# A change to a kernel

A Trainium2 kernel in raw Bass. Each change is traced through the code before it is run; then its result is given, and at the end why.

## The inputs

The reference program's inputs, by name, type and shape:

~~~text
x: float32 [8, 100, 256]
ctx_1024: float32 [8, 361, 256]
mask_Bx1x1xS2_bk0: bool [8, 1, 1, 361]
L0_xattn_Wq: float32 [256, 256]
L0_xattn_Wk: float32 [256, 256]
L0_xattn_Wv: float32 [256, 256]
L0_xattn_Wo: float32 [256, 256]
L0_xattn_rel_bias: float32 [16, 32]
L0_ffn_w_gate: float32 [768, 256]
L0_ffn_w_up: float32 [768, 256]
L0_ffn_w_down: float32 [256, 768]
~~~

## The kernel

This version passes the check below. Parts that the changes do not touch are left out, as marked.

~~~python
from contextlib import ExitStack
import numpy as np
import concourse.bass as bass
from concourse import mybir
ALU = mybir.AluOpType
ACT = mybir.ActivationFunctionType
AX = mybir.AxisListType
F32 = mybir.dt.float32
F32R = mybir.dt.float32r
BF16 = mybir.dt.bfloat16
I16 = mybir.dt.int16
U16 = mybir.dt.uint16
U8 = mybir.dt.uint8
RMAX = bass.bass_isa.ReduceOp.max
P = 128
B, TQ, TK, DM = 8, 100, 361, 256
H, DK = 16, 16
GH = 4
NG = H // GH
NI = B * NG
NH = NI * GH
KC = DM // P
NT = 3
KT = (TK + NT - 1) // NT
TKE = TK + TK % 2
TKP = NT * KT
HW = 4 * DK
PW = 2 * (HW + DK)
NTOK = B * TQ
HALF = NTOK // 2
FF = 768
FC = FF // P
WBLK = 32
NBLK = FC * DM // WBLK
NREL = TQ + TK - 1
NBUCKET = 32
MASKED = float(2.0 ** 100)
LN_EPS = 1e-5
PRODUCTS = [(0, 0), (0, 1), (1, 0)]
ACT_QMAX = 32767.0
W_QMAX = 7.0
MIN_SCALE = 1e-12
UBITS = 65536.0
ROUND = 1.5 * 2.0 ** 23
FAR_FROM = [8, 12, 16, 23, 32, 46, 64, 91]
def bucket_of(rel):
    dist = abs(rel)
    bucket = dist if dist < 8 else 7 + sum(dist >= d for d in FAR_FROM)
    return bucket + (NBUCKET // 2 if rel > 0 else 0)
def build(nc, x, ctxT, mask, wqT, wkT, wvT, woT, relT, w_gate, w_up, w_down, onehot, hmask, ident, out):
    rel_row = nc.dram_tensor("rel_row", [H, NREL], F32, kind="Internal")
    with ExitStack() as ctx:
        def sb(name, shape, dt=F32):
            return ctx.enter_context(nc.sbuf_tensor(name, shape, dt))
        def sem(name):
            return ctx.enter_context(nc.semaphore(name))
        bank = [ctx.enter_context(nc.psum_tensor(f"bank{n}", [P, 512], F32)) for n in range(8)]
        region_ctx = sb("region_ctx", [P, B * KC * TKP])
        region_bias = sb("region_bias", [P, H * TK])
        region_v = sb("region_v", [P, NI * NT * GH * DK])
        region_ffw = sb("region_ffw", [P, 3 * FC * DM])
        region_w = sb("region_w", [P, 3 * KC * DM])
# ... lines 63 to 66 left out
        x_sb = sb("x_sb", [TQ, B, DM])
# ... lines 68 to 70 left out
        ident_sb = sb("ident_sb", [P, P])
# ... lines 72 to 77 left out
        ffw = region_ffw[:].rearrange("p (m n) -> p m n", m=3)
# ... lines 79 to 81 left out
        xn = region_x[0:TQ, :].rearrange("p (b d) -> p b d", b=B)
# ... lines 83 to 93 left out
        attnT = region_xT[:].rearrange("p (s n) -> p s n", s=NI // 2)
        stats = sb("stats", [TQ, B, 6])
        mv = sb("mv", [TQ, B, 2])
        veps = sb("veps", [TQ, B])
        rstd = sb("rstd", [TQ, B])
# ... lines 99 to 102 left out
        part = sb("part", [P, 5, 2 * FC])
        amax = sb("amax", [P, 5])
        gmax = sb("gmax", [P, 5])
        scl = sb("scl", [P, 5, 4])
        unit = sb("unit", [P, 2])
        wT = region_k[:, 0:6 * FC * DM].rearrange("p (m s n) -> p m s n", m=3, s=2)
        xq = region_q[:, 0:2 * KC * NTOK].rearrange("p (s k n) -> p s k n", s=2, k=KC)
        oq = [t[:, 0:FC * NTOK].rearrange("p (k n) -> p k n", k=FC) for t in (region_q, region_k)]
        gate, up = (t[:, 0:FC * NTOK].rearrange("p (c n) -> p c n", c=FC) for t in (region_ctx, region_bias))
        g_int, u_int = (region_v[:, m * FC * NTOK // 2:(m + 1) * FC * NTOK // 2].bitcast(I16).rearrange("p (c n) -> p c n", c=FC)
                        for m in range(2))
        s_int = region_ffw[:, 0:FC * NTOK // 2].bitcast(U16).rearrange("p (c n) -> p c n", c=FC)
        x_int = region_ffw[:, FC * NTOK // 2:(FC + KC) * NTOK // 2].bitcast(I16).rearrange("p (c n) -> p c n", c=KC)
# ... lines 116 to 119 left out
        ln_var, ln_rstd, xn_done = sem("ln_var"), sem("ln_rstd"), sem("xn_done")
# ... lines 121 to 126 left out
        pt_ready = sem("pt_ready")
        o_ready, rsum_done, attn_done = sem("o_ready"), sem("rsum_done"), sem("attn_done")
        tail_pe, tail_act, tail_dve = sem("tail_pe"), sem("tail_act"), sem("tail_dve")
        amax_ready, gmax_ready, scale_ready = sem("amax_ready"), sem("gmax_ready"), sem("scale_ready")
        sig_ready, sint_ready = sem("sig_ready"), sem("sint_ready")
        XT_BEFORE, Q_BEFORE = 3, 4
        def of_batch(b):
            return [("k", b, m) for m in range(KC)] + [("v", b, t) for t in range(NT)]
# ... lines 135 to 141 left out
        def on_dve(n):
            return jobs[n][0] in ("q", "k")
        def dve_after(n):
            return sum(on_dve(m) for m in range(n + 1))
        def bank_free(eng, n):
            if n >= 8:
                eng.wait_ge(act_evac, n - 7)
                if on_dve(n - 8):
                    eng.wait_ge(dve_evac, dve_after(n - 8))
        first_job, last_job = {}, {}
        for n, (kind, _, _) in enumerate(jobs):
# ... lines 153 to 155 left out
        P_WO, P_XT, P_GU = 9 + B // 2, 9 + B, 9 + B + 4 * FC
        A_GU = 9 + B // 2
        T_RES = 9 + B // 2
        T_XT = T_RES + 1
        T_O = T_XT + 1
        T_OUT = T_O
        FILLS = 7
        SCALES_AFTER, ROUND_AFTER = (2, 3, 4), (4, 5, 6)
        block = ctx.enter_context(nc.Block())
        @block.sync
        def _(sp):
            sp.dma_start(onehot_sb[:], onehot).then_inc(loaded["const"], 16)
            sp.dma_start(rel_sb[:], relT).then_inc(loaded["const"], 16)
            sp.dma_start(wk_sb, wkT.rearrange("(c p) m -> p c m", p=P)).then_inc(loaded["wk"], 16)
            for b in range(B):
                sp.dma_start(ctxT_sb[:, b], ctxT[:, b]).then_inc(ctx_loaded[b], 16)
            sp.wait_ge(act_evac, first_job["rel"] + 1)
            sp.dma_start(rel_row.ap(), relrow_sb[:]).then_inc(relrow_stored, 16)
            sp.wait_ge(relrow_stored, 16)
            window = bass.AP(rel_row, 0, [[1, TQ], [NREL, H], [1, TK]])
            sp.dma_start(bias_sb[:], window).then_inc(bias_loaded, 16)
            for c in range(B // 2):
                sp.wait_ge(tail_dve, T_OUT + c + 1)
                sp.dma_start(out[:, 2 * c:2 * c + 2, :], x_sb[:, 2 * c:2 * c + 2, :]).then_inc(out_stored, 16)
            sp.wait_ge(out_stored, 16 * (B // 2))
        @block.gpsimd
        def _(pool):
            steps = [0]
            def link(ins):
                steps[0] += 1
                ins.then_inc(pool_step, 1)
                pool.wait_ge(pool_step, steps[0])
            pool.dma_start(mask_u8, mask.rearrange("b n -> (b n)").partition_broadcast(TQ)).then_inc(loaded["mask"], 16)
            nc.gpsimd.memset(mhalf[:], -0.5).then_inc(fill_done, 1)
            nc.gpsimd.memset(kst[:, :, TK:].bitcast(F32), 0.0).then_inc(fill_done, 1)
            nc.gpsimd.memset(amax[:], 0.0).then_inc(fill_done, 1)
            def rsqrt_of_var(n):
                pool.wait_ge(ln_var, n)
                link(nc.gpsimd.tensor_scalar(veps[:], mv[:, :, 1], LN_EPS, None, ALU.add))
                nc.gpsimd.tensor_tensor(rstd[:], veps[:], mhalf[:], ALU.pow).then_inc(ln_rstd, 1)
            rsqrt_of_var(1)
            pool.wait_ge(loaded["mask"], 16)
            nc.gpsimd.tensor_scalar(mask_add[:].rearrange("p b n -> p (b n)"), mask_u8, -1.0, MASKED,
                                    ALU.add, ALU.mult).then_inc(mask_done, 1)
            def prepare(b, g, i):
                u = g % 2
                pool.wait_ge(loaded["const"], 64)
                if not (isinstance(i, int) and i < 2):
                    pool.wait_ge(scores_ready, i * GH - GH)
                nc.gpsimd.tensor_tensor(
                    qm[:, u, 0], qh[:, bass.ds(i, 1), :].bitcast(F32).to_broadcast([P, GH, TQ]),
                    hmask_sb[:].unsqueeze(2).to_broadcast([P, GH, TQ]), ALU.mult).then_inc(qm_high, 1)
                pool.wait_ge(mask_done, 1)
                if not (isinstance(i, int) and i < 2):
                    pool.wait_ge(z_done, i * GH - GH)
                nc.gpsimd.tensor_tensor(
                    mbias[:, u], bias_sb[:, g * GH:(g + 1) * GH, :],
                    mask_add[:, bass.ds(b, 1), :].to_broadcast([TQ, GH, TK]), ALU.add).then_inc(bias_ready, 1)
            def blocks(m):
                return ffw[:, m, :].rearrange("p (n k) -> p n k", k=WBLK)
            for m in range(3):
                pool.wait_ge(winv_done, m + 1)
                nc.gpsimd.tensor_tensor(blocks(m), blocks(m), winv[:, m, :].unsqueeze(2).to_broadcast([P, NBLK, WBLK]),
                                        ALU.mult).then_inc(wdiv_done, 1)
            for m in range(3):
                pool.wait_ge(wround_done, m + 1)
                nc.gpsimd.tensor_tensor(blocks(m), blocks(m), wscale[:, m, :].unsqueeze(2).to_broadcast([P, NBLK, WBLK]),
                                        ALU.mult).then_inc(ffw_done, 1)
            pool.wait_ge(job_done, last_job["xT"] + 1)
            pairs = v_st[:].rearrange("p u t a w -> p (u t a) w")
            for at, n, value in ((0, 2 * DK, 0.0), (2 * DK, DK, 1.0), (3 * DK, HW, 0.0), (HW + 3 * DK, DK, 1.0)):
                nc.gpsimd.memset(pairs[:, :, at:at + n], value).then_inc(fill_done, 1)
            pool.wait_ge(act_evac, last_job["q"] + 1)
            pool.wait_ge(dve_evac, dve_after(last_job["q"]))
            pool.wait_ge(bias_loaded, 16)
            pool.wait_ge(job_done, half_used)
            for g in range(NG):
                prepare(0, g, g)
            with nc.gpsimd.Fori(1, B) as b:
                for g in range(NG):
                    prepare(b, g, b * NG + g)
            rsqrt_of_var(2)
            for n in range(5):
                pool.wait_ge(amax_ready, n + 1)
                nc.gpsimd.partition_all_reduce(gmax[:, n:n + 1], amax[:, n:n + 1], P, RMAX).then_inc(gmax_ready, 1)
        @block.tensor
        def _(pe):
# ... lines 243 to 305 left out
            def two_steps(p, last):
                static = isinstance(p, int)
                for j in range(8):
                    if not (last and j + 3 >= 8):
                        m = p * 8 + (j + 3)
                        jj = (j + 3) % 8
                        scores(None, jj, m, p * 2 + (j + 3) // GH, static and m < 4)
                    n = p * 8 + j
                    bk = bank[4 + j % 2]
                    pe.wait_ge(prob_ready, n + 1)
                    if not (static and n < 2):
                        pe.wait_ge(pt_ready, n - 1)
                    for t in range(NT):
                        mm = nc.tensor.transpose(bk[0:KT, t * TQ:(t + 1) * TQ], prob[:, j % 4, t * KT:(t + 1) * KT],
                                                 ident_sb[0:TQ, 0:TQ])
                    mm.then_inc(t_ready, 1)
                    if j > 0:
                        weigh(p, j - 1)
                    elif not (static and p == 0):
                        weigh(p - 1, 7)
# ... lines 326 to 334 left out
            pe.wait_ge(ffw_done, 3)
            pe.wait_ge(z_done, NH)
            pe.wait_ge(pt_ready, NH)
            pe.wait_ge(attn_done, NI)
            for r in range(9):
                m, c = r // 3, r % 3
                if r >= 8:
                    pe.wait_ge(tail_dve, r - 7)
                for j in range(4):
                    t = 4 * c + j
                    at = (t % FC) * DM + (t // FC) * P if m < 2 else (t % KC) * FF + (t // KC) * P
                    mm = nc.tensor.transpose(bank[r % 8][:, j * P:(j + 1) * P], ffw[:, m, at:at + P], ident_sb[:])
                mm.then_inc(tail_pe, 1)
            pe.wait_ge(loaded["wo"], 16)
            pe.wait_ge(tail_dve, 9)
            for c in range(B // 2):
                for j in range(2):
                    for k in range(KC):
                        mm = nc.tensor.matmul(bank[4 + c][0:TQ, j * DM:(j + 1) * DM], attnT[:, (2 * c + j) * KC + k, :],
                                              wo_sb[:, k, :], start=(k == 0), stop=(k == KC - 1))
                mm.then_inc(tail_pe, 1)
            for c in range(B // 2):
                pe.wait_ge(xn_done, B // 2 + c + 1)
# ... lines 358 to 361 left out
                mm.then_inc(tail_pe, 1)
            pe.wait_ge(tail_dve, T_XT)
            for r in range(4 * FC):
                m, fc, hf = r // (2 * FC), r // 2 % FC, r % 2
                pe.wait_ge(tail_act, A_GU + max(r - 7, 0))
# ... lines 367 to 371 left out
                mm.then_inc(tail_pe, 1)
            pe.wait_ge(tail_act, A_GU + 4 * FC)
            for c in range(B // 2):
                pe.wait_ge(tail_dve, T_O)
                for j in range(2):
                    for k in range(FC):
                        for ws, xs in PRODUCTS:
                            mm = nc.tensor.matmul(bank[c][0:TQ, j * DM:(j + 1) * DM], oq[xs][:, k, (2 * c + j) * TQ:(2 * c + j + 1) * TQ],
                                                  wT[:, 2, ws, k * DM:(k + 1) * DM], start=(k == 0 and (ws, xs) == PRODUCTS[0]),
                                                  stop=(k == FC - 1 and (ws, xs) == PRODUCTS[-1]))
                mm.then_inc(tail_pe, 1)
        @block.scalar
        def _(act):
            act.dma_start(x_sb[:], x).then_inc(loaded["x"], 16)
            act.dma_start(ident_sb[:], ident).then_inc(loaded["const"], 16)
            act.dma_start(hmask_sb[:], hmask).then_inc(loaded["const"], 16)
            act.dma_start(wv_sb[:], wvT.rearrange("(c p) m -> p c m", p=P)).then_inc(loaded["wv"], 16)
            act.dma_start(wq_sb, wqT.rearrange("(c p) g m -> p c g m", p=P)).then_inc(loaded["wq"], 16)
# ... lines 390 to 422 left out
            def exponent(p, j, m):
                act.wait_ge(z_done, m + 1)
                nc.scalar.activation(prob[:, j % 4, 0:TK], prob[:, j % 4, 0:TK], ACT.Exp, bias=nmax[:, j % 4:j % 4 + 1],
                                     scale=-1.0).then_inc(prob_ready, 1)
            def two_steps(p, last):
                for j in range(8):
                    n = p * 8 + j
                    if not (last and j == 7):
                        exponent(p, (j + 1) % 8, n + 1)
                    act.wait_ge(t_ready, n + 1)
                    if not (isinstance(n, int) and n < 4):
                        act.wait_ge(o_ready, n - 3)
                    nc.scalar.copy(pT[:, j % 4, :], bank[4 + j % 2][0:KT, 0:NT * TQ]).then_inc(pt_ready, 1)
                    if j == 1:
                        stage_values(p * 2 + 1, 1)
                    if j == 5 and not last:
                        stage_values(p * 2 + 2, 0)
# ... lines 440 to 447 left out
            for r in range(9):
                act.wait_ge(tail_pe, r + 1)
                nc.scalar.copy(wT[:, r // 3, 0, r % 3 * 512:(r % 3 + 1) * 512], bank[r % 8][:]).then_inc(tail_act, 1)
            act.wait_ge(tail_pe, P_XT)
            act.wait_ge(scale_ready, 1)
            for c in range(B // 2):
                nc.scalar.activation(x_int[:, :, 2 * c * TQ:2 * (c + 1) * TQ],
                                     bank[c][:, 0:4 * TQ].rearrange("p (k n) -> p k n", k=KC),
                                     ACT.Copy, scale=scl[:, 0, 2:3]).then_inc(tail_act, 1)
            def gate_up(r):
                m, fc, hf = r // (2 * FC), r // 2 % FC, r % 2
                act.wait_ge(tail_pe, P_XT + r + 1)
                nc.scalar.copy((gate, up)[m][:, fc, hf * HALF:(hf + 1) * HALF], bank[r % 8][:, 0:HALF]).then_inc(tail_act, 1)
            for r in range(4 * FC):
                gate_up(r)
            act.wait_ge(scale_ready, 2)
            for fc in range(FC):
                act.wait_ge(sint_ready, fc + 1)
                nc.scalar.activation(gate[:, fc, :], g_int[:, fc, :], ACT.Sigmoid,
                                     scale=scl[:, 1, 1:2]).then_inc(sig_ready, 1)
        @block.vector
        def _(dve):
            steps = [0]
            def link(ins):
                steps[0] += 1
                ins.then_inc(dve_step, 1)
                dve.wait_ge(dve_step, steps[0])
            def variance(rep):
                for b in range(B):
                    if rep:
                        if b % 2 == 0:
                            dve.wait_ge(tail_pe, 9 + b // 2 + 1)
                            link(nc.vector.tensor_tensor(x_sb[:, b:b + 2, :], bank[4 + b // 2][0:TQ, :].rearrange("p (j d) -> p j d", j=2),
                                                         x_sb[:, b:b + 2, :], ALU.add))
                            dve.sem_inc(tail_dve, 1)
                    ins = nc.vector.bn_stats(stats[:, b, :], x_sb[:, b, :])
                link(ins)
                for b in range(B):
                    ins = nc.vector.bn_aggr(mv[:, b, :], stats[:, b, :])
                ins.then_inc(ln_var, 1)
            def normalize_tokens(rep):
                dve.wait_ge(ln_rstd, rep + 1)
                for b in range(B):
                    ins = nc.vector.tensor_scalar(xn[:, b, :], x_sb[:, b, :], mv[:, b, 0:1], rstd[:, b:b + 1],
                                                  ALU.subtract, ALU.mult)
                    if b % 2 == 1:
                        ins.then_inc(xn_done, 1)
            def weight_scales(m):
                link(nc.vector.tensor_reduce(wmax[:, m, :], ffw[:, m, :].rearrange("p (n k) -> p n k", k=WBLK), AX.X, ALU.max,
                                             apply_absolute_value=True))
                link(nc.vector.tensor_scalar(wscale[:, m, :], wmax[:, m, :], 1.0 / W_QMAX, MIN_SCALE, ALU.mult, ALU.max))
                nc.vector.reciprocal(winv[:, m, :], wscale[:, m, :]).then_inc(winv_done, 1)
            def round_weights(m):
                dve.wait_ge(wdiv_done, m + 1)
                link(nc.vector.tensor_scalar(ffw[:, m, :], ffw[:, m, :], ROUND, -ROUND, ALU.add, ALU.add))
                nc.vector.tensor_scalar(ffw[:, m, :], ffw[:, m, :], W_QMAX, -W_QMAX - 1.0, ALU.min, ALU.max).then_inc(wround_done, 1)
            dve.wait_ge(loaded["x"], 16)
            variance(0)
            for n, (kind, a, c) in enumerate(jobs):
                if not on_dve(n):
                    continue
                bk = bank[n % 8]
                dve.wait_ge(act_evac, n + 1)
                if kind == "q":
                    part_of = [t[:].rearrange("p (b g) q -> p b g q", g=NG)[:, c * B // 2:(c + 1) * B // 2, a, :] for t in (qh, ql)]
# ... lines 513 to 520 left out
                if (kind, c) == ("k", KC - 1):
                    if a == 0:
                        normalize_tokens(0)
                    if a in SCALES_AFTER:
                        dve.wait_ge(loaded["ffw"], 48)
                        weight_scales(SCALES_AFTER.index(a))
                    if a in ROUND_AFTER:
# ... lines 528 to 547 left out
            def normalize(i, u, s):
                dve.wait_ge(o_ready, i * GH + GH)
                o = bank[6 + u]
                nc.vector.reciprocal(rsum[:, u, :], o[:, 0:TQ]).then_inc(rsum_done, 1)
                dve.wait_ge(rsum_done, i + 1)
                for pair in range(2):
                    values, sums = pair * HW, pair * HW + 2 * DK
                    rows = (2 * u + pair) * 2 * DK
                    ins = nc.vector.tensor_tensor(
                        attnT[rows:rows + 2 * DK, bass.ds(s, 1), :].rearrange("p a n -> p (a n)"), o[values:values + 2 * DK, 0:TQ],
                        rsum[sums:sums + 2 * DK, u, :], ALU.mult)
                ins.then_inc(attn_done, 1)
            def two_steps(p, last):
                for j in range(8):
                    if not (last and j + 2 >= 8):
                        biased((j + 2) % 8, p * 8 + j + 2, p * 2 + (j + 2) // GH)
                    if j == 1 and not (isinstance(p, int) and p == 0):
                        normalize(p * 2 - 1, 1, p - 1)
                    if j == 5:
                        normalize(p * 2, 0, p)
                    if j % GH == 2 and not last:
                        mask_low(p * 2 + 2 + j // GH, j // GH)
# ... lines 570 to 581 left out
            for r in range(9):
                dve.wait_ge(tail_act, r + 1)
                wcols = slice(r % 3 * 512, (r % 3 + 1) * 512)
                nc.vector.tensor_tensor(wT[:, r // 3, 1, wcols], bank[r % 8][:], wT[:, r // 3, 0, wcols].bitcast(F32),
                                        ALU.subtract).then_inc(tail_dve, 1)
            variance(1)
            normalize_tokens(1)
            def scale_of(n, s_in):
                t, s, inv, f = (scl[:, n, c:c + 1] for c in range(4))
                dve.wait_ge(gmax_ready, n + 1)
                if s_in is None:
                    link(nc.vector.tensor_scalar(s, gmax[:, n:n + 1], 1.0 / ACT_QMAX, MIN_SCALE, ALU.mult, ALU.max))
                    nc.vector.reciprocal(inv, s).then_inc(scale_ready, 1)
                    return
                link(nc.vector.tensor_scalar(t, gmax[:, n:n + 1], s_in, 1.0 / ACT_QMAX, ALU.mult, ALU.mult))
                link(nc.vector.tensor_scalar(s, t, MIN_SCALE, None, ALU.max))
                link(nc.vector.reciprocal(inv, s))
                link(nc.vector.tensor_tensor(f, inv, s_in, ALU.mult))
                dve.sem_inc(scale_ready, 1)
            dve.wait_ge(xn_done, B)
            nc.vector.tensor_reduce(amax[0:TQ, 0:1], xn[:], AX.XY, ALU.max, apply_absolute_value=True).then_inc(amax_ready, 1)
            scale_of(0, None)
            dve.wait_ge(tail_act, A_GU)
            link(nc.vector.tensor_copy(xq[:, 0], x_int[:]))
            nc.vector.tensor_tensor(xq[:, 1], x_int[:], xq[:, 0].bitcast(F32), ALU.subtract).then_inc(tail_dve, 1)
            def maxima(n, m):
                for r in range(2 * FC):
                    dve.wait_ge(tail_act, A_GU + m * 2 * FC + r + 1)
                    ins = nc.vector.tensor_reduce(part[:, n, r:r + 1], (gate, up)[m][:, r // 2, r % 2 * HALF:(r % 2 + 1) * HALF],
                                                  AX.X, ALU.max, apply_absolute_value=True)
                link(ins)
                nc.vector.tensor_reduce(amax[:, n:n + 1], part[:, n, 0:2 * FC], AX.X, ALU.max).then_inc(amax_ready, 1)
            maxima(1, 0)
            scale_of(1, scl[:, 0, 1:2])
            for fc in range(FC):
                nc.vector.tensor_scalar(g_int[:, fc, :], gate[:, fc, :], scl[:, 1, 3:4], None, ALU.mult).then_inc(sint_ready, 1)
            maxima(2, 1)
            scale_of(2, scl[:, 0, 1:2])
            for fc in range(FC):
                nc.vector.tensor_scalar(u_int[:, fc, :], up[:, fc, :], scl[:, 2, 3:4], None, ALU.mult)
            for fc in range(FC):
                dve.wait_ge(sig_ready, fc + 1)
                link(nc.vector.tensor_scalar(s_int[:, fc, :], gate[:, fc, :], UBITS, None, ALU.mult))
                link(nc.vector.tensor_tensor(gate[:, fc, :], g_int[:, fc, :], s_int[:, fc, :], ALU.mult))
                ins = nc.vector.tensor_reduce(part[:, 3, fc:fc + 1], gate[:, fc, :], AX.X, ALU.max, apply_absolute_value=True)
            link(ins)
            nc.vector.tensor_reduce(amax[:, 3:4], part[:, 3, 0:FC], AX.X, ALU.max).then_inc(amax_ready, 1)
            unit = scl[:, 0, 3:4]
            link(nc.vector.tensor_scalar(unit, scl[:, 1, 1:2], 1.0 / UBITS, None, ALU.mult))
            scale_of(3, unit)
            for fc in range(FC):
                link(nc.vector.tensor_scalar(g_int[:, fc, :], gate[:, fc, :], scl[:, 3, 3:4], None, ALU.mult))
                link(nc.vector.tensor_tensor(up[:, fc, :], g_int[:, fc, :], u_int[:, fc, :], ALU.mult))
                ins = nc.vector.tensor_reduce(part[:, 4, fc:fc + 1], up[:, fc, :], AX.X, ALU.max, apply_absolute_value=True)
            link(ins)
            nc.vector.tensor_reduce(amax[:, 4:5], part[:, 4, 0:FC], AX.X, ALU.max).then_inc(amax_ready, 1)
            unit = scl[:, 0, 0:1]
            link(nc.vector.tensor_tensor(unit, scl[:, 3, 1:2], scl[:, 2, 1:2], ALU.mult))
            scale_of(4, unit)
            for fc in range(FC):
                link(nc.vector.tensor_scalar(g_int[:, fc, :], up[:, fc, :], scl[:, 4, 3:4], None, ALU.mult))
                link(nc.vector.tensor_copy(oq[0][:, fc, :], g_int[:, fc, :]))
                ins = nc.vector.tensor_tensor(oq[1][:, fc, :], g_int[:, fc, :], oq[0][:, fc, :].bitcast(F32), ALU.subtract)
            ins.then_inc(tail_dve, 1)
            for c in range(B // 2):
                dve.wait_ge(tail_pe, P_GU + c + 1)
                nc.vector.scalar_tensor_tensor(
                    out=x_sb[:, 2 * c:2 * c + 2, :].rearrange("p j d -> p (j d)"), in0=bank[c][0:TQ, :],
                    scalar=scl[0:TQ, 4, 1:2], in1=x_sb[:, 2 * c:2 * c + 2, :].rearrange("p j d -> p (j d)"),
                    op0=ALU.mult, op1=ALU.add).then_inc(tail_dve, 1)
def kernel(x, ctx_1024, mask_Bx1x1xS2_bk0, L0_xattn_Wq, L0_xattn_Wk, L0_xattn_Wv, L0_xattn_Wo, L0_xattn_rel_bias,
# ... lines 653 to 680 left out
    for name, a in layout.items():
        a = np.ascontiguousarray(a)
        arrays[f"in_{name}"] = a
        args.append(nc.dram_tensor(f"in_{name}", a.shape, mybir.dt.from_np(a.dtype), kind="ExternalInput").ap())
    out = nc.dram_tensor("out_y", (TQ, B, DM), F32, kind="ExternalOutput").ap()
# ... lines 686 to 689 left out
~~~

## The check

Each version is built for the chip and then run in the instruction-level simulator with its race detector on. The run must end, and the outputs must be finite and agree with the reference within bounds. A version can fail by a data race, a semaphore race, a deadlock, NaN or inf, wrong values, a read of memory that it has not written, or a refusal by the build. The simulator fills memory that was never written with NaN and refuses most reads of bytes that still belong to an earlier tile.

## Change 1, to the kernel above

~~~diff
--- before.py
+++ after.py
@@ -9,6 +9,7 @@
 F32R = mybir.dt.float32r
 BF16 = mybir.dt.bfloat16
 I16 = mybir.dt.int16
+I32 = mybir.dt.int32
 U16 = mybir.dt.uint16
 U8 = mybir.dt.uint8
 RMAX = bass.bass_isa.ReduceOp.max
@@ -112,7 +113,9 @@
         g_int, u_int = (region_v[:, m * FC * NTOK // 2:(m + 1) * FC * NTOK // 2].bitcast(I16).rearrange("p (c n) -> p c n", c=FC)
                         for m in range(2))
         s_int = region_ffw[:, 0:FC * NTOK // 2].bitcast(U16).rearrange("p (c n) -> p c n", c=FC)
-        x_int = region_ffw[:, FC * NTOK // 2:(FC + KC) * NTOK // 2].bitcast(I16).rearrange("p (c n) -> p c n", c=KC)
+        gated_int, out_int = (t[:, 0:FC * NTOK].bitcast(I32).rearrange("p (c n) -> p c n", c=FC)
+                              for t in (region_ctx, region_bias))
+        x_int = region_w[:, 0:KC * NTOK // 2].bitcast(I16).rearrange("p (c n) -> p c n", c=KC)
         loaded = {n: sem(f"loaded_{n}") for n in ("x", "wq", "wk", "wv", "wo", "const", "mask", "ffw")}
         ctx_loaded = [sem(f"ctx_loaded{b}") for b in range(B)]
         relrow_stored, bias_loaded, out_stored = sem("relrow_stored"), sem("bias_loaded"), sem("out_stored")
@@ -126,9 +129,16 @@
         scores_ready, z_done, prob_ready, t_ready = sem("scores_ready"), sem("z_done"), sem("prob_ready"), sem("t_ready")
         pt_ready = sem("pt_ready")
         o_ready, rsum_done, attn_done = sem("o_ready"), sem("rsum_done"), sem("attn_done")
-        tail_pe, tail_act, tail_dve = sem("tail_pe"), sem("tail_act"), sem("tail_dve")
+        wo_made, res_done = sem("wo_made"), sem("res_done")
+        w_turned, w_high, w_low = sem("w_turned"), sem("w_high"), sem("w_low")
+        x_turned, xint_act, xint_dve = sem("x_turned"), sem("xint_act"), sem("xint_dve")
+        x_high, x_low = sem("x_high"), sem("x_low")
         amax_ready, gmax_ready, scale_ready = sem("amax_ready"), sem("gmax_ready"), sem("scale_ready")
-        sig_ready, sint_ready = sem("sig_ready"), sem("sint_ready")
+        gu_made, gu_copied, gint_done = sem("gu_made"), sem("gu_copied"), sem("gint_done")
+        sig_done, sint_done, h_done = sem("sig_done"), sem("sint_done"), sem("h_done")
+        uint_done, hint_act, hint_dve, o_done = sem("uint_done"), sem("hint_act"), sem("hint_dve"), sem("o_done")
+        oint_done, o_high, o_low = sem("oint_done"), sem("o_high"), sem("o_low")
+        down_made, y_done = sem("down_made"), sem("y_done")
         XT_BEFORE, Q_BEFORE = 3, 4
         def of_batch(b):
             return [("k", b, m) for m in range(KC)] + [("v", b, t) for t in range(NT)]
@@ -153,12 +163,11 @@
             first_job.setdefault(kind, n)
             last_job[kind] = n
         half_used = jobs.index(("v", 3, NT - 1)) + 1
-        P_WO, P_XT, P_GU = 9 + B // 2, 9 + B, 9 + B + 4 * FC
-        A_GU = 9 + B // 2
-        T_RES = 9 + B // 2
-        T_XT = T_RES + 1
-        T_O = T_XT + 1
-        T_OUT = T_O
+        WGROUPS = 9
+        W_GATE, W_UP = 3, 6
+        GROUPS = 4 * FC
+        def group(r):
+            return r // (2 * FC), r // FC % 2, r % FC
         FILLS = 7
         SCALES_AFTER, ROUND_AFTER = (2, 3, 4), (4, 5, 6)
         block = ctx.enter_context(nc.Block())
@@ -175,9 +184,15 @@
             window = bass.AP(rel_row, 0, [[1, TQ], [NREL, H], [1, TK]])
             sp.dma_start(bias_sb[:], window).then_inc(bias_loaded, 16)
             for c in range(B // 2):
-                sp.wait_ge(tail_dve, T_OUT + c + 1)
+                sp.wait_ge(y_done, 2 * c + 2)
                 sp.dma_start(out[:, 2 * c:2 * c + 2, :], x_sb[:, 2 * c:2 * c + 2, :]).then_inc(out_stored, 16)
             sp.wait_ge(out_stored, 16 * (B // 2))
+        def turned(c):
+            return bank[c][:, 0:4 * TQ].rearrange("p (k n) -> p k n", k=KC)
+        def of_tokens(t, c):
+            return t[:, :, 2 * c * TQ:2 * (c + 1) * TQ]
+        def gated(eng, fc):
+            eng.wait_ge(hint_act if fc % 2 else hint_dve, fc // 2 + 1)
         @block.gpsimd
         def _(pool):
             steps = [0]
@@ -235,9 +250,21 @@
                 for g in range(NG):
                     prepare(b, g, b * NG + g)
             rsqrt_of_var(2)
-            for n in range(5):
+            def over_partitions(n):
                 pool.wait_ge(amax_ready, n + 1)
                 nc.gpsimd.partition_all_reduce(gmax[:, n:n + 1], amax[:, n:n + 1], P, RMAX).then_inc(gmax_ready, 1)
+            over_partitions(0)
+            over_partitions(1)
+            for fc in range(FC):
+                pool.wait_ge(sint_done, fc + 1)
+                nc.gpsimd.tensor_tensor(gated_int[:, fc, :], g_int[:, fc, :], s_int[:, fc, :], ALU.mult).then_inc(h_done, 1)
+            over_partitions(2)
+            over_partitions(3)
+            for fc in range(FC - 1):
+                pool.wait_ge(uint_done, fc + 1)
+                gated(pool, fc)
+                nc.gpsimd.tensor_tensor(out_int[:, fc, :], g_int[:, fc, :], u_int[:, fc, :], ALU.mult).then_inc(o_done, 1)
+            over_partitions(4)
         @block.tensor
         def _(pe):
             pe.wait_ge(loaded["const"], 64)
@@ -332,54 +359,74 @@
                 two_steps(p, False)
             two_steps(NI // 2 - 1, True)
             weigh(NI // 2 - 1, 7)
+            def turn_weights(r):
+                m, c = r // 3, r % 3
+                bk = bank[4 + r % 4]
+                if r >= 4:
+                    pe.wait_ge(w_low, r - 3)
+                for j in range(4):
+                    n = 4 * c + j
+                    at = (n % FC) * DM + (n // FC) * P if m < 2 else (n % KC) * FF + (n // KC) * P
+                    mm = nc.tensor.transpose(bk[:, j * P:(j + 1) * P], ffw[:, m, at:at + P], ident_sb[:])
+                mm.then_inc(w_turned, 1)
             pe.wait_ge(ffw_done, 3)
+            pe.wait_ge(pt_ready, NH)
             pe.wait_ge(z_done, NH)
-            pe.wait_ge(pt_ready, NH)
-            pe.wait_ge(attn_done, NI)
-            for r in range(9):
-                m, c = r // 3, r % 3
-                if r >= 8:
-                    pe.wait_ge(tail_dve, r - 7)
-                for j in range(4):
-                    t = 4 * c + j
-                    at = (t % FC) * DM + (t // FC) * P if m < 2 else (t % KC) * FF + (t // KC) * P
-                    mm = nc.tensor.transpose(bank[r % 8][:, j * P:(j + 1) * P], ffw[:, m, at:at + P], ident_sb[:])
-                mm.then_inc(tail_pe, 1)
+            turn_weights(0)
+            turn_weights(1)
             pe.wait_ge(loaded["wo"], 16)
-            pe.wait_ge(tail_dve, 9)
             for c in range(B // 2):
+                pe.wait_ge(attn_done, 2 * NG * (c + 1))
                 for j in range(2):
                     for k in range(KC):
-                        mm = nc.tensor.matmul(bank[4 + c][0:TQ, j * DM:(j + 1) * DM], attnT[:, (2 * c + j) * KC + k, :],
+                        mm = nc.tensor.matmul(bank[c][0:TQ, j * DM:(j + 1) * DM], attnT[:, (2 * c + j) * KC + k, :],
                                               wo_sb[:, k, :], start=(k == 0), stop=(k == KC - 1))
-                mm.then_inc(tail_pe, 1)
+                mm.then_inc(wo_made, 1)
+            for r in range(2, 6):
+                turn_weights(r)
             for c in range(B // 2):
+                pe.wait_ge(res_done, c + 1)
                 pe.wait_ge(xn_done, B // 2 + c + 1)
                 for j in range(2):
                     for k in range(KC):
                         mm = nc.tensor.transpose(bank[c][:, (2 * k + j) * TQ:(2 * k + j + 1) * TQ],
                                                  xn[:, 2 * c + j, k * P:(k + 1) * P], ident_sb[0:TQ, 0:TQ])
-                mm.then_inc(tail_pe, 1)
-            pe.wait_ge(tail_dve, T_XT)
-            for r in range(4 * FC):
-                m, fc, hf = r // (2 * FC), r // 2 % FC, r % 2
-                pe.wait_ge(tail_act, A_GU + max(r - 7, 0))
+                mm.then_inc(x_turned, 1)
+            for r in range(6, WGROUPS):
+                turn_weights(r)
+            pe.wait_ge(w_low, W_GATE)
+            for r in range(GROUPS):
+                m, hf, fc = group(r)
+                if fc == 0 and m == 0:
+                    pe.wait_ge(x_low, B // 4 * (hf + 1))
+                if r == 4:
+                    pe.wait_ge(w_low, WGROUPS)
+                if r >= 8:
+                    pe.wait_ge(gu_copied, r - 7)
                 for k in range(KC):
                     for ws, xs in PRODUCTS:
                         mm = nc.tensor.matmul(bank[r % 8][:, 0:HALF], wT[:, m, ws, k * FF + fc * P:k * FF + (fc + 1) * P],
                                               xq[:, xs, k, hf * HALF:(hf + 1) * HALF], start=(k == 0 and (ws, xs) == PRODUCTS[0]),
                                               stop=(k == KC - 1 and (ws, xs) == PRODUCTS[-1]))
-                mm.then_inc(tail_pe, 1)
-            pe.wait_ge(tail_act, A_GU + 4 * FC)
-            for c in range(B // 2):
-                pe.wait_ge(tail_dve, T_O)
-                for j in range(2):
-                    for k in range(FC):
-                        for ws, xs in PRODUCTS:
-                            mm = nc.tensor.matmul(bank[c][0:TQ, j * DM:(j + 1) * DM], oq[xs][:, k, (2 * c + j) * TQ:(2 * c + j + 1) * TQ],
-                                                  wT[:, 2, ws, k * DM:(k + 1) * DM], start=(k == 0 and (ws, xs) == PRODUCTS[0]),
-                                                  stop=(k == FC - 1 and (ws, xs) == PRODUCTS[-1]))
-                mm.then_inc(tail_pe, 1)
+                mm.then_inc(gu_made, 1)
+            def down(b, k, ws, xs):
+                first, final = (k == 0 and (ws, xs) == PRODUCTS[0]), (k == FC - 1 and (ws, xs) == (0, 1))
+                return nc.tensor.matmul(bank[b][0:TQ, 0:DM], oq[xs][:, k, b * TQ:(b + 1) * TQ],
+                                        wT[:, 2, ws, k * DM:(k + 1) * DM], start=first, stop=final)
+            pe.wait_ge(gu_copied, GROUPS)
+            for k in range(FC - 1):
+                pe.wait_ge(o_high, k + 1)
+                for b in range(B):
+                    down(b, k, 0, 0)
+                    down(b, k, 1, 0)
+                pe.wait_ge(o_low, k + 1)
+                for b in range(B):
+                    down(b, k, 0, 1)
+            pe.wait_ge(o_low, FC)
+            for b in range(B):
+                down(b, FC - 1, 0, 0)
+                down(b, FC - 1, 1, 0)
+                down(b, FC - 1, 0, 1).then_inc(down_made, 1)
         @block.scalar
         def _(act):
             act.dma_start(x_sb[:], x).then_inc(loaded["x"], 16)
@@ -445,26 +492,45 @@
             with nc.scalar.Fori(1, NI // 2 - 1) as p:
                 two_steps(p, False)
             two_steps(NI // 2 - 1, True)
-            for r in range(9):
-                act.wait_ge(tail_pe, r + 1)
-                nc.scalar.copy(wT[:, r // 3, 0, r % 3 * 512:(r % 3 + 1) * 512], bank[r % 8][:]).then_inc(tail_act, 1)
-            act.wait_ge(tail_pe, P_XT)
+            def weights_high(r):
+                act.wait_ge(w_turned, r + 1)
+                nc.scalar.copy(wT[:, r // 3, 0, r % 3 * 512:(r % 3 + 1) * 512], bank[4 + r % 4][:]).then_inc(w_high, 1)
+            for r in range(6):
+                weights_high(r)
             act.wait_ge(scale_ready, 1)
+            for c in range(B // 4):
+                act.wait_ge(x_turned, c + 1)
+                nc.scalar.activation(of_tokens(x_int, c), turned(c), ACT.Copy, scale=scl[:, 0, 2:3]).then_inc(xint_act, 1)
             for c in range(B // 2):
-                nc.scalar.activation(x_int[:, :, 2 * c * TQ:2 * (c + 1) * TQ],
-                                     bank[c][:, 0:4 * TQ].rearrange("p (k n) -> p k n", k=KC),
-                                     ACT.Copy, scale=scl[:, 0, 2:3]).then_inc(tail_act, 1)
-            def gate_up(r):
-                m, fc, hf = r // (2 * FC), r // 2 % FC, r % 2
-                act.wait_ge(tail_pe, P_XT + r + 1)
-                nc.scalar.copy((gate, up)[m][:, fc, hf * HALF:(hf + 1) * HALF], bank[r % 8][:, 0:HALF]).then_inc(tail_act, 1)
-            for r in range(4 * FC):
-                gate_up(r)
+                if c < B // 4:
+                    act.wait_ge(xint_act, c + 1)
+                else:
+                    act.wait_ge(xint_dve, c - B // 4 + 1)
+                nc.scalar.copy(of_tokens(xq[:, 0], c), of_tokens(x_int, c)).then_inc(x_high, 1)
+            for r in range(6, WGROUPS):
+                weights_high(r)
+            def copy_group(r):
+                m, hf, fc = group(r)
+                act.wait_ge(gu_made, r + 1)
+                nc.scalar.copy((gate, up)[m][:, fc, hf * HALF:(hf + 1) * HALF], bank[r % 8][:, 0:HALF]).then_inc(gu_copied, 1)
+            for r in range(2 * FC + 2):
+                copy_group(r)
             act.wait_ge(scale_ready, 2)
             for fc in range(FC):
-                act.wait_ge(sint_ready, fc + 1)
-                nc.scalar.activation(gate[:, fc, :], g_int[:, fc, :], ACT.Sigmoid,
-                                     scale=scl[:, 1, 1:2]).then_inc(sig_ready, 1)
+                act.wait_ge(gint_done, fc + 1)
+                nc.scalar.activation(gate[:, fc, :], g_int[:, fc, :], ACT.Sigmoid, scale=scl[:, 1, 1:2]).then_inc(sig_done, 1)
+                if fc < FC - 1:
+                    copy_group(2 * FC + 2 + 2 * fc)
+                act.wait_ge(sig_done, fc + 1)
+                nc.scalar.activation(s_int[:, fc, :], gate[:, fc, :], ACT.Copy, scale=UBITS).then_inc(sint_done, 1)
+                if fc < FC - 1:
+                    copy_group(2 * FC + 3 + 2 * fc)
+            act.wait_ge(scale_ready, 3)
+            for fc in range(FC):
+                nc.scalar.activation(u_int[:, fc, :], up[:, fc, :], ACT.Copy, scale=scl[:, 2, 3:4]).then_inc(uint_done, 1)
+                if fc % 2 == 1:
+                    act.wait_ge(scale_ready, 4)
+                    nc.scalar.activation(g_int[:, fc, :], gated_int[:, fc, :], ACT.Copy, scale=scl[:, 3, 3:4]).then_inc(hint_act, 1)
         @block.vector
         def _(dve):
             steps = [0]
@@ -472,26 +538,15 @@
                 steps[0] += 1
                 ins.then_inc(dve_step, 1)
                 dve.wait_ge(dve_step, steps[0])
-            def variance(rep):
-                for b in range(B):
-                    if rep:
-                        if b % 2 == 0:
-                            dve.wait_ge(tail_pe, 9 + b // 2 + 1)
-                            link(nc.vector.tensor_tensor(x_sb[:, b:b + 2, :], bank[4 + b // 2][0:TQ, :].rearrange("p (j d) -> p j d", j=2),
-                                                         x_sb[:, b:b + 2, :], ALU.add))
-                            dve.sem_inc(tail_dve, 1)
-                    ins = nc.vector.bn_stats(stats[:, b, :], x_sb[:, b, :])
-                link(ins)
+            def variance():
                 for b in range(B):
                     ins = nc.vector.bn_aggr(mv[:, b, :], stats[:, b, :])
                 ins.then_inc(ln_var, 1)
-            def normalize_tokens(rep):
-                dve.wait_ge(ln_rstd, rep + 1)
-                for b in range(B):
-                    ins = nc.vector.tensor_scalar(xn[:, b, :], x_sb[:, b, :], mv[:, b, 0:1], rstd[:, b:b + 1],
-                                                  ALU.subtract, ALU.mult)
-                    if b % 2 == 1:
-                        ins.then_inc(xn_done, 1)
+            def normalize_tokens(b):
+                ins = nc.vector.tensor_scalar(xn[:, b, :], x_sb[:, b, :], mv[:, b, 0:1], rstd[:, b:b + 1],
+                                              ALU.subtract, ALU.mult)
+                if b % 2 == 1:
+                    ins.then_inc(xn_done, 1)
             def weight_scales(m):
                 link(nc.vector.tensor_reduce(wmax[:, m, :], ffw[:, m, :].rearrange("p (n k) -> p n k", k=WBLK), AX.X, ALU.max,
                                              apply_absolute_value=True))
@@ -502,7 +557,10 @@
                 link(nc.vector.tensor_scalar(ffw[:, m, :], ffw[:, m, :], ROUND, -ROUND, ALU.add, ALU.add))
                 nc.vector.tensor_scalar(ffw[:, m, :], ffw[:, m, :], W_QMAX, -W_QMAX - 1.0, ALU.min, ALU.max).then_inc(wround_done, 1)
             dve.wait_ge(loaded["x"], 16)
-            variance(0)
+            for b in range(B):
+                ins = nc.vector.bn_stats(stats[:, b, :], x_sb[:, b, :])
+            link(ins)
+            variance()
             for n, (kind, a, c) in enumerate(jobs):
                 if not on_dve(n):
                     continue
@@ -520,7 +578,9 @@
                 ins.then_inc(dve_evac, 1)
                 if (kind, c) == ("k", KC - 1):
                     if a == 0:
-                        normalize_tokens(0)
+                        dve.wait_ge(ln_rstd, 1)
+                        for b in range(B):
+                            normalize_tokens(b)
                     if a in SCALES_AFTER:
                         dve.wait_ge(loaded["ffw"], 48)
                         weight_scales(SCALES_AFTER.index(a))
@@ -579,13 +639,37 @@
                 two_steps(p, False)
             two_steps(NI // 2 - 1, True)
             normalize(NI - 1, 1, NI // 2 - 1)
-            for r in range(9):
-                dve.wait_ge(tail_act, r + 1)
+            def weights_low(r):
+                dve.wait_ge(w_high, r + 1)
                 wcols = slice(r % 3 * 512, (r % 3 + 1) * 512)
-                nc.vector.tensor_tensor(wT[:, r // 3, 1, wcols], bank[r % 8][:], wT[:, r // 3, 0, wcols].bitcast(F32),
-                                        ALU.subtract).then_inc(tail_dve, 1)
-            variance(1)
-            normalize_tokens(1)
+                nc.vector.tensor_tensor(wT[:, r // 3, 1, wcols], bank[4 + r % 4][:], wT[:, r // 3, 0, wcols].bitcast(F32),
+                                        ALU.subtract).then_inc(w_low, 1)
+            weights_low(0)
+            weights_low(1)
+            for c in range(B // 2):
+                dve.wait_ge(wo_made, c + 1)
+                pair = x_sb[:, 2 * c:2 * c + 2, :]
+                nc.vector.tensor_tensor(pair, bank[c][0:TQ, :].rearrange("p (j d) -> p j d", j=2), pair,
+                                        ALU.add).then_inc(res_done, 1)
+                dve.wait_ge(res_done, c + 1)
+                for b in (2 * c, 2 * c + 1):
+                    ins = nc.vector.bn_stats(stats[:, b, :], x_sb[:, b, :])
+            link(ins)
+            variance()
+            weights_low(2)
+            weights_low(3)
+            dve.wait_ge(ln_rstd, 2)
+            for c in range(B // 2 + 1):
+                if c < B // 2:
+                    normalize_tokens(2 * c)
+                    normalize_tokens(2 * c + 1)
+                if c > 0:
+                    dve.wait_ge(xn_done, B // 2 + c)
+                    ins = nc.vector.tensor_reduce(part[0:TQ, 0, c - 1:c], xn[:, 2 * c - 2:2 * c, :], AX.XY, ALU.max,
+                                                  apply_absolute_value=True)
+            link(ins)
+            nc.vector.tensor_reduce(amax[0:TQ, 0:1], part[0:TQ, 0, 0:B // 2], AX.X, ALU.max).then_inc(amax_ready, 1)
+            weights_low(4)
             def scale_of(n, s_in):
                 t, s, inv, f = (scl[:, n, c:c + 1] for c in range(4))
                 dve.wait_ge(gmax_ready, n + 1)
@@ -598,57 +682,67 @@
                 link(nc.vector.reciprocal(inv, s))
                 link(nc.vector.tensor_tensor(f, inv, s_in, ALU.mult))
                 dve.sem_inc(scale_ready, 1)
-            dve.wait_ge(xn_done, B)
-            nc.vector.tensor_reduce(amax[0:TQ, 0:1], xn[:], AX.XY, ALU.max, apply_absolute_value=True).then_inc(amax_ready, 1)
             scale_of(0, None)
-            dve.wait_ge(tail_act, A_GU)
-            link(nc.vector.tensor_copy(xq[:, 0], x_int[:]))
-            nc.vector.tensor_tensor(xq[:, 1], x_int[:], xq[:, 0].bitcast(F32), ALU.subtract).then_inc(tail_dve, 1)
-            def maxima(n, m):
-                for r in range(2 * FC):
-                    dve.wait_ge(tail_act, A_GU + m * 2 * FC + r + 1)
-                    ins = nc.vector.tensor_reduce(part[:, n, r:r + 1], (gate, up)[m][:, r // 2, r % 2 * HALF:(r % 2 + 1) * HALF],
-                                                  AX.X, ALU.max, apply_absolute_value=True)
+            for c in range(B // 4, B // 2):
+                dve.wait_ge(x_turned, c + 1)
+                nc.vector.tensor_scalar(of_tokens(x_int, c), turned(c), scl[:, 0, 2:3], None, ALU.mult).then_inc(xint_dve, 1)
+            for c in range(B // 2):
+                dve.wait_ge(x_high, c + 1)
+                nc.vector.tensor_tensor(of_tokens(xq[:, 1], c), of_tokens(x_int, c), of_tokens(xq[:, 0], c).bitcast(F32),
+                                        ALU.subtract).then_inc(x_low, 1)
+            for r in range(5, WGROUPS):
+                weights_low(r)
+            def largest_of_group(r):
+                m, hf, fc = group(r)
+                dve.wait_ge(gu_copied, r + 1)
+                return nc.vector.tensor_reduce(part[:, 1 + m, hf * FC + fc:hf * FC + fc + 1],
+                                               (gate, up)[m][:, fc, hf * HALF:(hf + 1) * HALF],
+                                               AX.X, ALU.max, apply_absolute_value=True)
+            def largest(n, pieces, ins):
                 link(ins)
-                nc.vector.tensor_reduce(amax[:, n:n + 1], part[:, n, 0:2 * FC], AX.X, ALU.max).then_inc(amax_ready, 1)
-            maxima(1, 0)
+                nc.vector.tensor_reduce(amax[:, n:n + 1], part[:, n, 0:pieces], AX.X, ALU.max).then_inc(amax_ready, 1)
+            for r in range(2 * FC):
+                ins = largest_of_group(r)
+            largest(1, 2 * FC, ins)
             scale_of(1, scl[:, 0, 1:2])
             for fc in range(FC):
-                nc.vector.tensor_scalar(g_int[:, fc, :], gate[:, fc, :], scl[:, 1, 3:4], None, ALU.mult).then_inc(sint_ready, 1)
-            maxima(2, 1)
+                nc.vector.tensor_scalar(g_int[:, fc, :], gate[:, fc, :], scl[:, 1, 3:4], None, ALU.mult).then_inc(gint_done, 1)
+            link(nc.vector.tensor_scalar(unit[:, 0:1], scl[:, 1, 1:2], 1.0 / UBITS, None, ALU.mult))
+            largest_of_group(2 * FC)
+            ins = largest_of_group(2 * FC + 1)
+            for fc in range(FC):
+                if fc < FC - 1:
+                    largest_of_group(2 * FC + 2 + 2 * fc)
+                    ins = largest_of_group(2 * FC + 3 + 2 * fc)
+                else:
+                    largest(2, 2 * FC, ins)
+                dve.wait_ge(h_done, fc + 1)
+                gated_max = nc.vector.tensor_reduce(part[:, 3, fc:fc + 1], gated_int[:, fc, :], AX.X, ALU.max, apply_absolute_value=True)
+            largest(3, FC, gated_max)
             scale_of(2, scl[:, 0, 1:2])
+            scale_of(3, unit[:, 0:1])
+            for fc in range(0, FC, 2):
+                nc.vector.tensor_scalar(g_int[:, fc, :], gated_int[:, fc, :], scl[:, 3, 3:4], None, ALU.mult).then_inc(hint_dve, 1)
+            link(nc.vector.tensor_tensor(unit[:, 1:2], scl[:, 3, 1:2], scl[:, 2, 1:2], ALU.mult))
             for fc in range(FC):
-                nc.vector.tensor_scalar(u_int[:, fc, :], up[:, fc, :], scl[:, 2, 3:4], None, ALU.mult)
+                if fc == FC - 1:
+                    dve.wait_ge(uint_done, FC)
+                    gated(dve, fc)
+                    nc.vector.tensor_tensor(out_int[:, fc, :], g_int[:, fc, :], u_int[:, fc, :], ALU.mult).then_inc(o_done, 1)
+                dve.wait_ge(o_done, fc + 1)
+                ins = nc.vector.tensor_reduce(part[:, 4, fc:fc + 1], out_int[:, fc, :], AX.X, ALU.max, apply_absolute_value=True)
+            largest(4, FC, ins)
+            scale_of(4, unit[:, 1:2])
             for fc in range(FC):
-                dve.wait_ge(sig_ready, fc + 1)
-                link(nc.vector.tensor_scalar(s_int[:, fc, :], gate[:, fc, :], UBITS, None, ALU.mult))
-                link(nc.vector.tensor_tensor(gate[:, fc, :], g_int[:, fc, :], s_int[:, fc, :], ALU.mult))
-                ins = nc.vector.tensor_reduce(part[:, 3, fc:fc + 1], gate[:, fc, :], AX.X, ALU.max, apply_absolute_value=True)
-            link(ins)
-            nc.vector.tensor_reduce(amax[:, 3:4], part[:, 3, 0:FC], AX.X, ALU.max).then_inc(amax_ready, 1)
-            unit = scl[:, 0, 3:4]
-            link(nc.vector.tensor_scalar(unit, scl[:, 1, 1:2], 1.0 / UBITS, None, ALU.mult))
-            scale_of(3, unit)
-            for fc in range(FC):
-                link(nc.vector.tensor_scalar(g_int[:, fc, :], gate[:, fc, :], scl[:, 3, 3:4], None, ALU.mult))
-                link(nc.vector.tensor_tensor(up[:, fc, :], g_int[:, fc, :], u_int[:, fc, :], ALU.mult))
-                ins = nc.vector.tensor_reduce(part[:, 4, fc:fc + 1], up[:, fc, :], AX.X, ALU.max, apply_absolute_value=True)
-            link(ins)
-            nc.vector.tensor_reduce(amax[:, 4:5], part[:, 4, 0:FC], AX.X, ALU.max).then_inc(amax_ready, 1)
-            unit = scl[:, 0, 0:1]
-            link(nc.vector.tensor_tensor(unit, scl[:, 3, 1:2], scl[:, 2, 1:2], ALU.mult))
-            scale_of(4, unit)
-            for fc in range(FC):
-                link(nc.vector.tensor_scalar(g_int[:, fc, :], up[:, fc, :], scl[:, 4, 3:4], None, ALU.mult))
-                link(nc.vector.tensor_copy(oq[0][:, fc, :], g_int[:, fc, :]))
-                ins = nc.vector.tensor_tensor(oq[1][:, fc, :], g_int[:, fc, :], oq[0][:, fc, :].bitcast(F32), ALU.subtract)
-            ins.then_inc(tail_dve, 1)
-            for c in range(B // 2):
-                dve.wait_ge(tail_pe, P_GU + c + 1)
-                nc.vector.scalar_tensor_tensor(
-                    out=x_sb[:, 2 * c:2 * c + 2, :].rearrange("p j d -> p (j d)"), in0=bank[c][0:TQ, :],
-                    scalar=scl[0:TQ, 4, 1:2], in1=x_sb[:, 2 * c:2 * c + 2, :].rearrange("p j d -> p (j d)"),
-                    op0=ALU.mult, op1=ALU.add).then_inc(tail_dve, 1)
+                nc.vector.tensor_scalar(g_int[:, fc, :], out_int[:, fc, :], scl[:, 4, 3:4], None, ALU.mult).then_inc(oint_done, 1)
+                dve.wait_ge(oint_done, fc + 1)
+                nc.vector.tensor_copy(oq[0][:, fc, :], g_int[:, fc, :]).then_inc(o_high, 1)
+                dve.wait_ge(o_high, fc + 1)
+                nc.vector.tensor_tensor(oq[1][:, fc, :], g_int[:, fc, :], oq[0][:, fc, :].bitcast(F32), ALU.subtract).then_inc(o_low, 1)
+            for b in range(B):
+                dve.wait_ge(down_made, b + 1)
+                nc.vector.scalar_tensor_tensor(out=x_sb[:, b, :], in0=bank[b][0:TQ, 0:DM], scalar=scl[0:TQ, 4, 1:2],
+                                               in1=x_sb[:, b, :], op0=ALU.mult, op1=ALU.add).then_inc(y_done, 1)
 def kernel(x, ctx_1024, mask_Bx1x1xS2_bk0, L0_xattn_Wq, L0_xattn_Wk, L0_xattn_Wv, L0_xattn_Wo, L0_xattn_rel_bias,
            L0_ffn_w_gate, L0_ffn_w_up, L0_ffn_w_down):
     import concourse.bacc as bacc
~~~

### Trace

1. The hunks in order.
- Names: `I32` is added. `gated_int` and `out_int` are int32 views over columns 0:4800 of `region_ctx` and `region_bias`, the bytes of `gate` and `up`. `x_int` moves from `region_ffw` to columns 0:800 of `region_w`.
- Semaphores: the three tail counters are replaced by one per stage. `group(r)` orders the gate/up groups as m, hf, fc.
- SP: waits `y_done`.
- Pool: two products per chunk, one for the last chunk, are added between the all-reduces.
- PE: weights turn in banks 4..7, wo uses banks 0..3, gate/up uses 8 banks, down uses one bank per batch.
- ACT: keeps half of `x_int` and takes on `xq[:, 0]`, `s_int`, `u_int` and the odd chunks of the requantised `g_int`.
- DVE: tail split by pairs, groups and chunks. `unit` is now the old [P, 2] tensor.

2. Can PE start the tail while attention data is still in banks? `turn_weights(0)` and `(1)` write banks 4 and 5, whose last reader is ACT's `pT` copy; `pe.wait_ge(pt_ready, NH)` covers it. The wo matmuls write banks 0..3, the scores' banks; `z_done` at NH=128 comes first (`biased` is left out, so its bank read is known only through that count). DVE `normalize` may still read banks 6 and 7. Turn 2 is the first to write bank 6, after the c=3 wait `attn_done` ≥ 2*4*4 = 32 = NI.

3. Is `attn_done` ≥ 8(c+1) enough for `attnT`? Trip c reads s = (2c+j)*2+k, at most 4c+3. Slot s is filled by instances 2s and 2s+1, at most 8c+7. `normalize` increments in instance order, so 8(c+1) covers them.

4. ACT now writes `wT` over `region_k` before the last `normalize`. PE has read the keys by then: `w_turned` follows every scores matmul, and the Trainium skill's tensor-engine page says matmuls complete in program order. `normalize` touches banks, `rsum` and `attnT` only; nothing printed puts `rsum` in `region_k`.

5. Weight turns: r reuses the bank of r-4 and waits `w_low` r-3. r=4 needs 1 and r=5 needs 2; DVE gives both before the residual. r=6 needs 3, r=7 needs 4, r=8 needs 5; DVE runs low 2 and 3 after `variance()`, and low 4 before `scale_of(0)`. ACT has run high 0..5 by then. `w_low` also implies ACT's bank read, through `w_high`. No cycle forms.

6. Residual: DVE waits `wo_made` c+1, adds, waits `res_done` c+1, then runs `bn_stats`, so its own read-after-write is fenced. The last `bn_stats` is linked before `bn_aggr`. The second normalisation takes `xn_done` from 4 to 8. PE waits 4+c+1 and `res_done`, so bank c has been read when it is rewritten. DVE's maximum of pair c-1 waits 4+c, which is that pair's increment.

7. Who still needs the bytes under the new `x_int`? The layout of `region_w` is left out, but its name and size suggest projection weights, possibly wo. Both writers come after `scale_ready` or its local link, hence after `xn`, after all `res_done` and after all wo matmuls. All projection reads are older. The 800 columns fit in 1536, and `ffw` may still be turning meanwhile, which the move permits.

8. `xq`: ACT converts c=0,1 from banks 0,1 and DVE c=2,3 from banks 2,3, so the two engines do not meet in a bank. ACT's copies wait `xint_act` 1,2 then `xint_dve` 1,2. DVE's subtraction waits `x_high`. Does group 0 overwrite an unread bank 0..3? It waits `x_low` 2: that implies `x_high` 2, and DVE's strict FIFO put its reads of banks 2,3 earlier. At r=4 bank 4 needs `w_low` 9. At r=6 hf becomes 1 and `x_low` 4 is asked. r=8 waits `gu_copied` 1, r=23 waits 16. Gate weights need 3 turns, up weights 6, which the wait for all 9 at r=4 covers. These counts agree.

9. ACT copies groups 0..13, then 14+2fc and 15+2fc for fc 0..4, ending at 23, in order, so `gu_copied` means the right group. ACT between them waits `gint_done`, which DVE gives after 12 copies only; PE needs only earlier copies. DVE's wait on copy 15+2fc precedes `h_done` fc+1, and ACT needs neither. That loop runs free.

10. `gated_int[fc]` overwrites `gate[fc]`. DVE reads gate (`gint_done`), sigmoid overwrites it, `sig_done` is awaited, ACT reads it into `s_int`, and Pool writes after `sint_done` fc+1. The read-write chain closes. The largest product is 32767*65535 = 2147385345, below 2^31, so int32 holds it; an fp32 rounding there is the old version's rounding too. Operands are in SBUF, so Pool may take them.

11. `largest(2, 2 * FC, ins)` at fc=5 links an instruction issued earlier, group 23's reduce at fc=4, with a `gated_max` between. No other `link` was called in between and that instruction carries no other increment, so `dve_step` stays ordered. `amax_ready` reaches 3 then 4; Pool finishes six products first, and those wait only on ACT. `scale_of(2)` and `(3)` then get 3 and 4.

12. `g_int` requantisation: even chunks on DVE, odd on ACT after `scale_ready` 4. Old readers were sigmoid on ACT and Pool's product, both before `h_done` 6. Pool's out product waits `uint_done` fc+1, by which ACT has read `up[fc]`, and `gated`: fc=0 `hint_dve` 1, fc=3 `hint_act` 2, fc=4 `hint_dve` 3. DVE's fc=5 asks `hint_act` 3. ACT waits nothing from these products.

13. `o_done` has two incrementers: is it a semaphore race? Pool makes exactly five. DVE waits `o_done` 5 in the fc=4 trip before issuing its own product, so its increment cannot stand in for Pool's, and only it can make 6. The wait before the reduce orders both kinds.

14. `unit` columns 0 and 1 are each linked before `scale_of` reads them. The final loop rewrites `g_int[fc]` after `o_done` 6, with a wait after each of its three steps. `oq[1]` covers columns 0:4800 of `region_k`, while down weights start at 6144; the gate/up weights below are dead after `gu_copied` 24. `oq[0]` covers dead `xq`.

15. Down: interleaving eight batches could clear another group's bits, but each batch has its own bank, so `start` at k=0 clears only its own. By the Trainium skill's PSUM page, first_mm clears the bank it targets. k=0..4 use `o_high` and `o_low` k+1, k=5 uses `o_low` 6, and each bank is read after `down_made` b+1. SP's 2c+2 on `y_done` matches two batches per store.

16. Weighing: no race, cycle or wrong count was found. The riskiest access is Pool's int32 write over `gate[fc]`, closed by `pool.wait_ge(sint_done, fc + 1)`; next is the shared `o_done`, closed by DVE's wait for 5. What remains is the acceptance of int32 operands in the absolute-value reduce, on which the Trainium skill does not say, and the unseen overlays. The forecast is a pass.

Verdict before the run: it passes the check (chance of passing: 80 in 100).

### Result

The version was refused by the build.

~~~text
AssertionError: tensor_tensor on nc.gpsimd: an integer mult needs in0, in1 and out of one dtype, got dt.int16, dt.uint16 and dt.int32 (neuron-cc: NCC_EBIR028 "Integer TensorTensor operation mult requires matching dtypes for all operands"); convert first, or use nc.vector.tensor_tensor
  line 780, in kernel: build(nc, *args, out)
  line 196, in build: @block.gpsimd
  line 260, in _: nc.gpsimd.tensor_tensor(gated_int[:, fc, :], g_int[:, fc, :], s_int[:, fc, :], ALU.mult).then_inc(h_done, 1)
~~~

## Trying a fix

The build refuses Pool's `gated_int` product. An integer mult on `nc.gpsimd` needs one dtype for in0, in1 and out, while line 260 gives `g_int` as int16, `s_int` as uint16 and `gated_int` as int32. The change moved this product from DVE to Pool and gave it an int32 output. The `out_int` loop below it repeats the slip, with int16, int16 and int32. A repair can give Pool equal dtypes or put both products on DVE. An int32 operand takes 4800 columns: `region_ffw` has 4608, and `region_v` has 6144 for both `g_int` and `u_int`. So matching views do not fit in place. DVE is the engine the message allows, and it already owns the last `out_int` chunk. The other new splits stay.

~~~diff
--- before.py
+++ after.py
@@ -256,13 +256,6 @@
             over_partitions(0)
             over_partitions(1)
-            for fc in range(FC):
-                pool.wait_ge(sint_done, fc + 1)
-                nc.gpsimd.tensor_tensor(gated_int[:, fc, :], g_int[:, fc, :], s_int[:, fc, :], ALU.mult).then_inc(h_done, 1)
             over_partitions(2)
             over_partitions(3)
-            for fc in range(FC - 1):
-                pool.wait_ge(uint_done, fc + 1)
-                gated(pool, fc)
-                nc.gpsimd.tensor_tensor(out_int[:, fc, :], g_int[:, fc, :], u_int[:, fc, :], ALU.mult).then_inc(o_done, 1)
             over_partitions(4)
         @block.tensor
@@ -717,4 +710,6 @@
                 else:
                     largest(2, 2 * FC, ins)
+                dve.wait_ge(sint_done, fc + 1)
+                nc.vector.tensor_tensor(gated_int[:, fc, :], g_int[:, fc, :], s_int[:, fc, :], ALU.mult).then_inc(h_done, 1)
                 dve.wait_ge(h_done, fc + 1)
                 gated_max = nc.vector.tensor_reduce(part[:, 3, fc:fc + 1], gated_int[:, fc, :], AX.X, ALU.max, apply_absolute_value=True)
@@ -726,8 +721,7 @@
             link(nc.vector.tensor_tensor(unit[:, 1:2], scl[:, 3, 1:2], scl[:, 2, 1:2], ALU.mult))
             for fc in range(FC):
-                if fc == FC - 1:
-                    dve.wait_ge(uint_done, FC)
-                    gated(dve, fc)
-                    nc.vector.tensor_tensor(out_int[:, fc, :], g_int[:, fc, :], u_int[:, fc, :], ALU.mult).then_inc(o_done, 1)
+                dve.wait_ge(uint_done, fc + 1)
+                gated(dve, fc)
+                nc.vector.tensor_tensor(out_int[:, fc, :], g_int[:, fc, :], u_int[:, fc, :], ALU.mult).then_inc(o_done, 1)
                 dve.wait_ge(o_done, fc + 1)
                 ins = nc.vector.tensor_reduce(part[:, 4, fc:fc + 1], out_int[:, fc, :], AX.X, ALU.max, apply_absolute_value=True)
~~~

No integer mult of mixed dtypes is left on Pool. On DVE, `sint_done` and `uint_done` still order ACT's reads before the overwrites, `gated` covers `g_int`, and `h_done` or `o_done` fences each product before its reduce. ACT's increments need none of these products, so no cycle forms. `o_done` now has one incrementer and reaches 6. The remaining risk is a hidden refusal or wrong value in the int32 reduces, or in an overlay that is left out. A pass is likely. Chance of passing: 77 in 100.

The patched version failed with a data race.

~~~text
RaceCondition: Single-core race (core 0)
READ(scl) without proper synchronization with prior op WRITE(scl) which is DVE instruction #600, but this READ is only synchronized with DVE instructions through #599.
Prior Instruction I-2087 : DVE Reciprocal wait:S[dve_step]>=13 out=[dt.float32@scl_set+2:[[20, 128], [1, 1]]] in=[dt.float32@scl_set+1:[[20, 128], [1, 1]]]  update:S[scale_ready]++1
Current Instruction I-2089 : DVE TensorScalarPtr wait:S[x_turned]>=3 out=[dt.int16@region_w_set+400:[[3072, 128], [800, 2], [1, 200]]] in=[dt.float32@bank2_set:[[512, 128], [1, 400]], dt.float32@scl_set+2:[[20, 128], [1, 1]]] op0=AluOpType.mult reverse0=False op1=AluOpType.bypass reverse1=False apply_transpose=False is_tensor_scalar_addr=False is_scalar_tensor_tensor=False is_tensor_tensor_scan=False negate_second_output=False  update:S[xint_dve]++1
~~~

### A second try, on top of the first

The first fault is gone: the version now builds and runs, and a second fault of the change shows. The message names DVE's Reciprocal, which writes column 2 of `scl` and increments `scale_ready`, and DVE's TensorScalarPtr, which reads that column as its scalar and waits only for `x_turned` ≥ 3. `scale_of(0, None)` ends with the reciprocal and returns without a link; its `s` step alone is linked. In the unchanged kernel only ACT read this value, after `scale_ready`. The change gave DVE half of `x_int` without that wait, and step 7 of the trace counted on a local link that is not there. Program order on DVE does not fence a read after a write. The repair is a wait for `scale_ready` ≥ 1. The other `scale_of` calls link `f`.

~~~diff
--- before.py
+++ after.py
@@ -677,4 +677,5 @@
                 dve.sem_inc(scale_ready, 1)
             scale_of(0, None)
+            dve.wait_ge(scale_ready, 1)
             for c in range(B // 4, B // 2):
                 dve.wait_ge(x_turned, c + 1)
~~~

The wait asks for the reciprocal's own increment, the first on `scale_ready`, so it closes the read of `scl` and cannot block. The later increments come from DVE after the wait, so they cannot disturb it. Among the remaining same-engine reads in the tail, `g_int` is fenced through `sint_done`, `hint_dve` or `oint_done`, and the products through `h_done` and `o_done`. What remains is a hidden clash in a left-out overlay or a wrong int32 value. A pass is likely. Chance of passing: 80 in 100.

The patched version passed the check.

The run confirms both cures: the build accepts the products on DVE, and the race is gone; the patched version was not run on a chip. Pool's share of the products is given up. The first try's "ACT's increments need none of these products" is false: `hint_act` waits for `scale_ready` ≥ 4, which follows all six `gated_int` products. No cycle forms, since only the `out_int` products need `hint_act`.

## Why change 1 failed

Pool accepts an integer mult only with equal dtypes for both inputs and the output; the rule comes from the build's message. The GPSIMD page of the Trainium skill states a neighbouring case, the exact 32-bit integer add. Before the change both products ran on `nc.vector` into float32. The second rule, from the Vector engine page, is that program order alone does not make DVE's read of a scalar safe after DVE's own write of it. Before the change ACT was the reader, and its wait on `scale_ready` ordered the read.

On a chip. The build refuses this version, so no program exists and nothing reaches a chip.

The trace in hindsight. Step 10 went wrong: "Operands are in SBUF, so Pool may take them." Only the memory was checked, not the dtypes that the instruction combines, although the views print `I16`, `U16` and `I32`. The step computed the int32 range instead. Step 12 passed the second product on its semaphores alone, and step 16 put its doubt on the absolute-value reduce, not on Pool.

Step 7 is also false in one part. It counts on a "local link" for DVE's own writer, but the only `link` in the branch that `scale_of(0, None)` takes covers `s`, not the reciprocal after it. The order that the step draws for `region_w` still holds, since DVE waits for `gmax_ready` first. So step 16's "no race, cycle or wrong count was found" missed a race that the build's refusal hid and the first try's run showed. Step 14 counts a wait after each of the three steps of the final loop, but DVE waits after the first two alone; PE's wait on `o_low` orders the third, so nothing turns on it.

To carry over. When a change puts an integer `tensor_tensor` mult on Pool, write down the dtypes of `in0`, `in1` and `out` from their bitcasts and require all three to be the same. When an engine starts to read a scalar that it computes itself, look for a wait that covers that write.
